# A change to a kernel

A Trainium2 kernel in raw Bass for eight cores. Each change is traced through the code before it is run; then its result is given, and at the end why.

## The inputs

From the reference program:

~~~python
kernel_name = 'mk_recurrent_d1_jaxref_2048_cb9241'
def setup_inputs(seed: int = 0):
    np.random.seed(seed)
    _w = jnp.asarray
    def _L0_attn_setup():
        import jax, jax.numpy as jnp
        import numpy as np
        B, L, DM, H, N = (4, 4096, 2048, 32, 128)
        HD = DM // H
        key = jax.random.key(seed)
        ks = jax.random.split(key, 6)
        x = jax.random.normal(ks[0], (B, L, DM), dtype=jnp.float32)
        Wx = jax.random.normal(ks[1], (DM, 2 * N + H), dtype=jnp.float32) * 0.02
        Wg = jax.random.normal(ks[2], (DM, DM), dtype=jnp.float32) * 0.02
        bg = jnp.zeros((DM,), dtype=jnp.float32)
        Wo = jax.random.normal(ks[3], (DM, DM), dtype=jnp.float32) * 0.02
        A = -1.0 + 0.1 * jax.random.normal(ks[4], (H, N), dtype=jnp.float32)
        Dp = jnp.ones((H,), dtype=jnp.float32)
        return {'x': x, 'Wx': Wx, 'Wg': Wg, 'bg': bg, 'Wo': Wo, 'A': A, 'Dp': Dp}
    _L0_attn_in = _L0_attn_setup()
    def _L0_ffn_setup():
        import jax, jax.numpy as jnp
        import numpy as np
        DIM = 2048
        INNER = 8192
        EPS_RMS = 1e-06
        EPS_Q = 1e-05
        def simple_rms_norm(x, dim):
            rms = jnp.sqrt(jnp.mean(x * x, axis=-1, keepdims=True) + EPS_RMS)
            return x / rms * dim ** (-0.5)
        def activation_quant(x):
            scale = 127.0 / jnp.clip(jnp.max(jnp.abs(x), axis=-1, keepdims=True), EPS_Q)
            return jnp.clip(jnp.round(x * scale), -128, 127) / scale
        def weight_quant(w):
            return jnp.sign(w) * jnp.mean(jnp.abs(w))
        def bit_linear(x, w, b, dim_in):
            x_norm = simple_rms_norm(x, dim_in)
            x_q = activation_quant(x_norm)
            w_q = weight_quant(w)
            return jnp.einsum('bsd,od->bso', x_q, w_q) + b
        key = jax.random.key(seed)
        k1, k2, k3, k4, k5 = jax.random.split(key, 5)
        bound1 = 1.0 / np.sqrt(DIM)
        bound2 = 1.0 / np.sqrt(INNER)
        return {'x': jax.random.normal(k1, (4, 2048, DIM), dtype=jnp.float32), 'w1': jax.random.uniform(k2, (INNER, DIM), jnp.float32, -bound1, bound1), 'b1': jax.random.uniform(k3, (INNER,), jnp.float32, -bound1, bound1), 'w2': jax.random.uniform(k4, (DIM, INNER), jnp.float32, -bound2, bound2), 'b2': jax.random.uniform(k5, (DIM,), jnp.float32, -bound2, bound2)}
    _L0_ffn_in = _L0_ffn_setup()
    _d = {
        "L0_attn_x": _L0_attn_in["x"],
        "L0_attn_Wx": _L0_attn_in["Wx"],
        "L0_attn_Wg": _L0_attn_in["Wg"],
        "L0_attn_bg": _L0_attn_in["bg"],
        "L0_attn_Wo": _L0_attn_in["Wo"],
        "L0_attn_A": _L0_attn_in["A"],
        "L0_attn_Dp": _L0_attn_in["Dp"],
        "L0_ffn_w1": _L0_ffn_in["w1"],
        "L0_ffn_b1": _L0_ffn_in["b1"],
        "L0_ffn_w2": _L0_ffn_in["w2"],
        "L0_ffn_b2": _L0_ffn_in["b2"],
    }
    _x0 = _d["L0_attn_x"]
    _d["L0_attn_x"] = jax.random.normal(jax.random.fold_in(jax.random.key(seed), 1), (4, 2048, 2048), dtype=_x0.dtype)
    del _x0
    return _d
~~~

## The kernel

This version passes the check below. Parts that the changes do not touch are left out, as marked.

~~~python
import numpy as np
import ml_dtypes
from contextlib import ExitStack
import concourse.bass as bass
import concourse.mybir as mybir
from concourse.bass_utils import run_bass_kernel_spmd
F32 = mybir.dt.float32
BF16 = mybir.dt.bfloat16
I32 = mybir.dt.int32
AF = mybir.ActivationFunctionType
ALU = mybir.AluOpType
AX = mybir.AxisListType
B_, T, D = 4, 2048, 2048
H, N, HD = 32, 128, 64
INNER = 8192
TOWN = 1024
NCORES = 8
SQD = float(np.sqrt(D))
MAGIC = 12582912.0
def build_program():
    nc = bass.Bass("TRN2", target_bir_lowering=False)
    def dram(name, shape, dt, kind="ExternalInput"):
        return nc.dram_tensor(name, shape, dt, kind=kind).ap()
    x_hbm = dram("x_sh", [T, D], F32)
    maskc_hbm = dram("maskc", [64, 1], F32)
    Wx_hbm = dram("Wx", [128, 16 * 320], F32)
    Wg_hbm = dram("Wg", [16, 128, 2048], F32)
    bgc_hbm = dram("bgc", [128, 16], F32)
    Wo_hbm = dram("Wo", [D, D], F32)
    At_hbm = dram("At", [N, H], F32)
    Dpc_hbm = dram("Dpc", [128, 16], F32)
    w1_hbm = dram("w1blk", [64, 128, 2048], F32)
    b1B_hbm = dram("b1B", [128, INNER], F32)
    w2_hbm = dram("w2blk", [64, 128, 2048], F32)
    b2B_hbm = dram("b2B", [128, D], F32)
    onehot_hbm = dram("onehot", [128, 95], F32)
    sel_hbm = dram("selst", [64, 16 * 128], BF16)
    bsel_hbm = dram("bsel", [64, H * 128], BF16)
    eyeb_hbm = dram("eyeb", [128, 128], BF16)
    out_hbm = dram("out", [TOWN, D], F32, "ExternalOutput")
    S1_hbm = dram("S1sc", [8, 16, 128, 512], F32, "Internal")
    S2_hbm = dram("S2sc", [24, 128, 512], F32, "Internal")
    s_hbm = dram("ssc", [32, 128, 512], F32, "Internal")
    al2_hbm = dram("al2sc", [1, 128], F32, "Internal")
    EARLY = [[(0, 0)], [(0, 1)], [(0, 2), (1, 0), (1, 1)], [(1, 2), (0, 3), (1, 3)],
             [(0, 4), (1, 4), (2, 0), (2, 1)], [(0, 5), (1, 5), (2, 2), (2, 3)],
             [(2, 4), (2, 5), (0, 6), (1, 6)], [(2, 6), (0, 7), (1, 7), (2, 7)]]
    NE = sum(len(tile) for tile in EARLY)
    GROUPS = [g for tile in EARLY for g in tile] + [(ib, t) for ib in range(3, 16) for t in range(8)]
    BLOCK_END = [max(n for n, g in enumerate(GROUPS) if g[0] == ib) + 1 for ib in range(16)]
    EVICT_MID = {2: (0,), 4: (4,), 5: (6,), 6: (10,), 7: (12,)}
    EVICT_END = {3: (2,), 5: (8,), 7: (14,)}
    EVICT_LAST = (16, 18, 20, 22)
    def early_groups(L):
        first = sum(len(g) for g in EARLY[:L])
        return range(first, first + len(EARLY[L]))
    def sign_of(n):
        return 4 * (n // 8 + 1) + (n % 8) // 2 if n % 2 == 0 and n // 8 < 15 else None
    def resum_of(n):
        return (n - 65) // 4 if n >= 65 and n % 4 == 1 else None
    def own_turn(n):
        return n - 32 if 32 <= n < 40 else None
    def other_factors_of(n):
        if n in (32, 36):
            return 8 + (n - 32) // 4
        return 10 + (n - 44) // 2 if 44 <= n < 56 and n % 2 == 0 else None
    def other_turn(n):
        return 8 + (n - 41) // 2 if 41 <= n < 56 and n % 2 else None
    def turn_of(n):
        return own_turn(n) if own_turn(n) is not None else other_turn(n)
    def proj_step(n):
        return n - 56 if 56 <= n < 60 else None
    U0 = 61
    def unit_of(n):
        return n - U0 if U0 <= n < U0 + 64 else None
    def weigh_of(n):
        return (n - U0 - 4) // 2 if n >= U0 + 4 and (n - U0) % 2 == 0 else None
    def ysum_of(n):
        return (n - U0 - 6) // 2 if n >= U0 + 6 and (n - U0) % 2 == 0 else None
    ROW_DVE = [0] + [2 * c for c in range(1, 16)]
    ROW_ACT = [0, 1, 3, 6, 8, 8, 10, 14, 18, 20, 22, 24, 24, 28, 32, 36]
    TURN_MID = {7: (0, 0), 8: (0, 2), 14: (1, 1), 15: (1, 3)}
    TURN_END = {7: (0, 1), 8: (0, 3), 13: (1, 0), 14: (1, 2)}
    def wo_ahead(t):
        return {2: range(0, 5), 3: range(7, 14), 4: range(16, 23), 5: range(25, 32)}.get(t, range(0))
    def wo_between(t, j):
        return {(2, 0): 5, (2, 2): 6, (3, 0): 14, (3, 2): 15, (4, 0): 23, (4, 2): 24}.get((t, j))
    WO_GELU = {(3, 1): (5, 6), (3, 3): (7, 8), (4, 1): (14, 15), (4, 3): (16, 17), (5, 1): (23, 24), (5, 3): (25, 26)}
    WO_SQUARE = {2: (0, 1), 3: (9, 10), 4: (18, 19), 5: (27, 28, 29, 30, 31)}
    WO_TURN = {(2, 3): (2, 3), (2, 7): (4,), (3, 1): (11,), (3, 3): (12,), (3, 7): (13,), (4, 1): (20,), (4, 3): (21,),
               (4, 7): (22,)}
    ORDER1 = [(q, True, False) for q in range(16)]
    for n in range(NE, 128):
        if sign_of(n) is not None:
            ORDER1.append((sign_of(n), True, True))
        if resum_of(n) is not None:
            ORDER1.append((resum_of(n), False, False))
    SIGNS1 = [sum(sg for _, sg, _ in ORDER1[:i + 1]) for i in range(len(ORDER1))]
    SUMS1 = [sum(sm for _, _, sm in ORDER1[:i + 1]) for i in range(len(ORDER1))]
    RESUMS1 = [sum(not sg for _, sg, _ in ORDER1[:i + 1]) for i in range(len(ORDER1))]
    PLACE1 = {q: i for i, (q, sg, _) in enumerate(ORDER1) if sg}
    REPLACE1 = {q: i for i, (q, sg, _) in enumerate(ORDER1) if not sg}
    ORDER2 = []
    for q in range(64):
        ORDER2.append((q, True, q < 48))
        if 16 <= q < 48 and q % 2:
            ORDER2.append((48 + (q - 16) // 2, False, True))
    SIGNS2 = [sum(s for _, s, _ in ORDER2[:i + 1]) for i in range(len(ORDER2))]
    SUMS2 = [sum(a for _, _, a in ORDER2[:i + 1]) for i in range(len(ORDER2))]
    PLACE2 = {q: i for i, (q, sign, _) in enumerate(ORDER2) if sign}
    LAST_SUM = max(i for i in range(len(ORDER2)) if ORDER2[i][2])
    def sums_upto(q):
        return [i for i in range(PLACE2[q] + 1) if ORDER2[i][2]]
    def f2_tile_end(db, t):
        return 8 * (16 * db + 15) + t + 1 if db < 3 else 8 * 60 + 4 * (t + 1)
    with ExitStack() as ctx:
        base = nc.sbuf_base
        base = (base + 31) // 32 * 32
        def sb(name, at, cols, dt):
            return nc.alloc_sbuf_tensor_at(name, [128, cols], dt, offset=base + at)
        KB = 1024
        ls = sb("ls", 0, 48, F32)
        magic = sb("magic", 192, 1, F32)
        qsm = sb("qsm", 256, 128, F32)
        eyeb = sb("eyeb_t", 768, 128, BF16)
        At = sb("At_t", 1024, 32, F32)
        Dpc = sb("Dpc_t", 1152, 16, F32)
        bgc = sb("bgc_t", 1216, 16, F32)
        onehot = sb("onehot_t", 1280, 95, F32)
        a1col = sb("a1col", 1664, 24, F32)
        alphas = sb("alphas", 1760, 4, F32)
        aw1 = sb("aw1", 206 * KB, 128, F32)
        onesf = sb("onesf", 206 * KB + 512, 128, F32)
        hs = sb("hs", 207 * KB + 512, 24, F32)
        maskc = sb("maskc_t", 207 * KB + 608, 1, F32)
        pexp = sb("pexp", 207 * KB + 640, 2, F32)
        bnb = sb("bnb", 207 * KB + 672, 24, F32)
        etmp = sb("etmp", 4 * KB, 512, F32)
        sl = [sb("sl0", 6 * KB, 16 * 512, BF16), sb("sl1", 118 * KB, 16 * 512, BF16),
              sb("sl2", 70 * KB, 16 * 512, BF16), sb("sl3", 86 * KB, 16 * 512, BF16)]
# ... lines 141 to 163 left out
        yfB = sb("yfB", 158 * KB, 16 * TOWN, BF16)
        b1B = sb("b1B_t", 6 * KB, INNER, F32)
        row = sb("row", 102 * KB, INNER, F32)
        k2c = [sb(f"k2c{i}", (134 + 2 * i) * KB, 1024, BF16) for i in range(4)]
        sqd = sb("sqd", 134 * KB, 2048, BF16)
        sev = [sb("sev0", 140 * KB, 512, F32), sb("sev1", 2 * KB, 512, F32), sb("sev2", 4 * KB, 512, F32)]
        WoB = [sb(f"WoB{i}", at * KB, 16 * 256, BF16) for i, at in enumerate((142, 150, 190, 198))]
        k2T = [sb(f"k2T{t}", at * KB, INNER, BF16) for t, at in enumerate((38, 54, 70, 86, 142, 158, 174, 190))]
# ... lines 172 to 181 left out
        pm = ctx.enter_context(nc.psum_tensor("pm", [128, 4096], F32))
        pmb = pm.bitcast(BF16)
        def S(name):
            return ctx.enter_context(nc.semaphore(name))
# ... lines 186 to 195 left out
        w1_in = [S(f"w1_in{i}") for i in range(3)]
        sgn1, abs1, f1_done = S("sgn1"), S("abs1"), S("f1_done")
        ev1_dve, ev1_act = S("ev1_dve"), S("ev1_act")
        s1_out = [S(f"s1_out{i}") for i in range(4)]
# ... lines 200 to 207 left out
        pg_done, pyb_done, gt_done, sf_done, yf_done = S("pg_done"), S("pyb_done"), S("gt_done"), S("sf_done"), S("yf_done")
        row_in = [S(f"row_in{i}") for i in range(4)]
        z_done, ge_done, sq2_done, mx_done = S("z_done"), S("ge_done"), S("sq2_done"), S("mx_done")
        hst, pw2_done = S("row_stat"), S("pw2_done")
        q1_done, q2_done, tp_done, tev_done = S("q1_done"), S("q2_done"), S("tp_done"), S("tev_done")
        wo_in = [S(f"wo_in{i}") for i in range(2)]
        wo_done, sev_done = S("wo_done"), S("sev_done")
        s_out = [S(f"s_out{i}") for i in range(3)]
        w2_in, w2p_in = [S(f"w2_in{i}") for i in range(3)], [S(f"w2p_in{i}") for i in range(3)]
        sgn2, abs2, f2_done = S("sgn2"), S("abs2"), S("f2_done")
# ... lines 218 to 228 left out
        def bank(b):
            return pm[:, b * 512:(b + 1) * 512]
        def bank_bf(b):
            return pmb[:, b * 1024:(b + 1) * 1024]
        def w2_ready(i):
            first = PLACE2[48]
            if i < first:
                return w2_in[i % 3], 16 * (i // 3 + 1)
            return w2p_in[i % 3], 16 * ((i - first) // 3 + 1)
        def s_place(v):
            return sin[v % 4] if v < 24 else sin8[v - 24]
        def x_place(v):
            return xin[v % 4] if v < 24 else xin8[v - 24] if v < 28 else xin[v - 28]
        def s_ready(v):
            return (s_in[v % 4], 16 * (v // 4 + 1)) if v < 24 else (s8_in[v - 24], 16)
        def x_ready(v):
            return (xf_in[v % 4], 16 * (v // 4 + 1)) if v < 24 else (x8_in[v - 24], 16)
        def wg_place(c):
            return c if c < 3 else (3, 4, 0)[c % 3]
        def wg_ready(c):
            return wg_in[c % 3], 16 * (c // 3 + 1)
        def gate_banks(c):
            return pm[:, 3072:4096] if c % 2 else pm[:, 0:1024]
        def spread_banks():
            return pm[:, 1024:2048]
        def sl_of(ib):
            return sl[ib] if ib < 4 else sl[ib % 2]
        def xl_ready(L):
            if L < 3:
                return xh_in[L], 16
            if L < 8:
                return xo_in[L % 3], 16 * (L // 3)
            return x_in[L % 2], 16 * ((L - 8) // 2 + 1)
        def x_tile(L):
            return xo[L % 3] if L < 8 else xt[L % 2]
        def normed_tile(L):
            return xno[L] if L < 8 else xnb[L % 2]
        def w1_ready(i):
            return w1_in[i % 3], 16 * (i // 3 + 1)
        def wo_place(p):
            return WoB[p] if p < 2 else WoB[2 + p % 2]
        def wo_bank(u):
            return bank((0, 1, 2, 3, 6, 7)[u % 6])
        def k2c_place(n):
            return k2c[n % 4] if n < 16 else k2c[n % 3]
        def by_chunks(dst, i, half):
            return dst.rearrange("p (k t) -> p k t", k=16)[:, 8 * half:8 * half + 8, i * 128:(i + 1) * 128]
        def src_bank(b):
            return bank_bf(b).rearrange("p (k t) -> p k t", k=8)
        @block.sync
        def _(e):
            def x_first(L):
                e.dma_start(out=xo[L][:], in_=x_hbm[TOWN + L * 128:TOWN + (L + 1) * 128, :]).then_inc(xh_in[L], 16)
            for i, (q, sign, summed) in enumerate(ORDER1):
                if i in (0, 2, 4):
                    x_first(i // 2)
                if i >= 3:
                    e.wait_ge(sgn1, SIGNS1[i - 3])
                    if SUMS1[i - 3]:
                        e.wait_ge(abs1, SUMS1[i - 3])
                    if RESUMS1[i - 3]:
                        e.wait_ge(resum1, RESUMS1[i - 3])
                e.dma_start(out=w1f[i % 3][:], in_=w1_hbm[q]).then_inc(w1_in[i % 3], 16)
            e.wait_ge(f1_done, 128)
            for i in range(4):
                e.wait_ge(s1_out[i], 16 * 32)
            e.wait_ge(sgn1, 64)
            e.wait_ge(abs1, 48)
            e.wait_ge(resum1, 16)
            for t in range(8):
                for c in range(4):
                    if t == 0:
                        e.dma_start(out=b1B[:, c * 2048:(c + 1) * 2048],
                                    in_=b1B_hbm[:, c * 2048:(c + 1) * 2048]).then_inc(row_in[c], 16)
                    else:
                        e.wait_ge(q2_done, 8 * (t - 1) + 2 * c + 2)
                    e.dma_start(out=row[:, c * 2048:(c + 1) * 2048].rearrange("p (b i) -> p b i", b=4),
                                in_=S1_hbm[t, 4 * c:4 * c + 4].rearrange("b p i -> p b i")).then_inc(row_in[c], 16)
            e.wait_ge(z_done, 32)
            def b2_load(db):
                e.dma_start(out=b2B[db % 2][:], in_=b2B_hbm[:, db * 512:(db + 1) * 512]).then_inc(b2_in[db % 2], 16)
            def final_loads(v):
                db, t = v // 8, v % 8
                if v in (8, 16):
                    e.wait_ge(fz_done, v)
                    b2_load(db + 1)
                if v == 0:
                    for i in range(8):
                        e.wait_ge(S2_out[i], 16 * 3)
                if db < 3:
                    if v >= 6:
                        e.wait_ge(o_out[v % 6], 16 * (v // 6))
                    e.dma_start(out=zb[v % 6][:], in_=S2_hbm[v]).then_inc(z_in[v % 6], 16)
                    if v >= 4:
                        e.wait_ge(ms_done, v - 3)
                elif v == 24:
                    e.wait_ge(sgn2, 64)
                e.dma_start(out=s_place(v)[:], in_=s_hbm[v]).then_inc(s_ready(v)[0], 16)
                if 4 <= v < 24:
                    e.wait_ge(ax_done, v - 3)
                if v == 28:
                    e.wait_ge(ax_done, 24)
                e.dma_start(out=x_place(v)[:],
                            in_=x_hbm[TOWN + t * 128:TOWN + (t + 1) * 128, db * 512:(db + 1) * 512]
                            ).then_inc(x_ready(v)[0], 16)
            def store_out(v):
                e.wait_ge(ax_done, v + 1)
                e.dma_start(out=out_hbm[(v % 8) * 128:(v % 8 + 1) * 128, (v // 8) * 512:(v // 8 + 1) * 512],
                            in_=zb[v % 6][:]).then_inc(o_out[v % 6], 16)
            for i in range(PLACE2[48]):
                if i >= 3:
                    e.wait_ge(sgn2, SIGNS2[i - 3])
                    e.wait_ge(abs2, SUMS2[i - 3])
                e.dma_start(out=w2f[i % 3][:], in_=w2_hbm[ORDER2[i][0]]).then_inc(w2_in[i % 3], 16)
                if i == 8:
                    e.wait_ge(q2_done, 64)
                    for j in range(3):
                        e.wait_ge(s_out[j], 16 * (11, 11, 10)[j])
                    b2_load(0)
                    b2_load(1)
            for v in range(32):
                final_loads(v)
                if v >= 3:
                    store_out(v - 3)
            for v in range(29, 32):
                store_out(v)
            for b in range(6):
                e.wait_ge(o_out[b], 16 * (6 if b < 2 else 5))
        @block.scalar
        def _(e):
            e.dma_start(out=eyeb[:], in_=eyeb_hbm).then_inc(eye_in, 16)
            def sign1(q):
                ib, i = q // 4, PLACE1[q]
                if q % 4 == 0 and ib >= 4:
                    e.wait_ge(f1_done, BLOCK_END[ib - 4 if ib < 6 else ib - 2])
                e.wait_ge(*w1_ready(i))
                e.activation(out=sl_of(ib)[:, (q % 4) * 2048:(q % 4 + 1) * 2048], in_=w1f[i % 3][:],
                             func=AF.Sign).then_inc(sgn1, 1)
            def resum(q):
                i = REPLACE1[q]
                e.wait_ge(*w1_ready(i))
                e.activation(out=w1f[i % 3][:], in_=w1f[i % 3][:], func=AF.Abs,
                             accum_out=aw1[:, q:q + 1]).then_inc(resum1, 1)
            def store1(n):
                ib, t = GROUPS[n]
                e.wait_ge((ev1_dve, ev1_act)[n % 2], n // 2 + 1)
                e.dma_start(out=S1_hbm[t, ib], in_=ev1[n % 4][:]).then_inc(s1_out[n % 4], 16)
            def evict1(n):
                if n % 2:
                    e.wait_ge(f1_done, n + 1)
                    if n >= 4:
                        e.wait_ge(s1_out[n % 4], 16 * (n // 4))
                    e.activation(out=ev1[n % 4][:], in_=bank(n % 4), func=AF.Copy).then_inc(ev1_act, 1)
                    store1(n - 1)
                    store1(n)
            def normed(L):
                o = 24 * (L % 2)
                e.wait_ge(nb_done, L + 1)
                if L >= 10:
                    e.wait_ge(tr_done, 2 * (L - 1))
                elif L >= 8:
                    e.wait_ge(v_done, 8)
                    e.wait_ge(xn_done, 8)
                e.activation(out=normed_tile(L)[:], in_=x_tile(L)[:], func=AF.Identity, scale=ls[:, o + 10:o + 11],
                             bias=ls[:, o + 12:o + 13]).then_inc(xn_done, 1)
            def evict_xn(L):
                if L == 0:
                    e.wait_ge(f1_done, max(BLOCK_END[2:4]))
                if L == 8:
                    e.wait_ge(tr_done, 16)
                e.wait_ge(tr_done, 2 * L + 1)
                e.activation(out=by_chunks(xnT_ow if L < 8 else xnT_ot, L % 8, 0), in_=src_bank(4),
                             func=AF.Copy).then_inc(evx_a, 1)
            def evict_odd(n):
                e.wait_ge(f1_done, n + 1)
                if n >= 4:
                    e.wait_ge(s1_out[n % 4], 16 * (n // 4))
                e.activation(out=ev1[n % 4][:], in_=bank(n % 4), func=AF.Copy).then_inc(ev1_act, 1)
            def evict_k1(L):
                for half in range(2):
                    e.wait_ge(trk_done, 2 * L + half + 1)
                    e.activation(out=by_chunks(k1T, L, half), in_=src_bank(6 + half), func=AF.Copy).then_inc(evk, 1)
# ... lines 411 to 428 left out
                if L == 5:
                    for dst, src in ((At[:], At_hbm), (Dpc[:], Dpc_hbm), (bgc[:], bgc_hbm), (onehot[:], onehot_hbm),
                                     (maskc[:64], maskc_hbm)):
                        e.dma_start(out=dst, in_=src).then_inc(const_in, 16)
            for n in early_groups(7):
                evict1(n)
            def project(p):
                idx = (2, 3, 0, 1)[p]
                c0 = idx * 512
                e.wait_ge(pB_done, p + 1)
                if p == 0:
                    e.wait_ge(xn_done, 16)
                e.activation(out=eB[:, c0:c0 + 512], in_=bank(6), func=AF.Exp).then_inc(eB_set, 1)
                e.wait_ge(pE_done, p + 1)
                if p >= 1:
                    e.wait_ge(lo_set, p)
                if idx < 2:
                    e.activation(out=etmp[:64], in_=bank(7)[:64], func=AF.Exp, bias=maskc[:64, 0:1]).then_inc(e_set, 1)
                else:
                    e.activation(out=etmp[:64], in_=bank(7)[:64], func=AF.Exp).then_inc(e_set, 1)
            def unit(r):
                h, d, a = r // 2, d_t[r % 6], a_t[r % 3]
                e.wait_ge(dm_done, r + 1)
                e.activation(out=d[:], in_=d[:], func=AF.Ln, bias=1.0).then_inc(ln_done, 1)
                e.wait_ge(ln_done, r + 1)
                if r >= 3:
                    e.wait_ge(sc_done, r - 2)
                e.activation(out=a[:], in_=d[:], func=AF.Exp, scale=At[:, h:h + 1]).then_inc(ex_done, 1)
                e.wait_ge(ex_done, r + 1)
                e.activation(out=d[:], in_=d[:], func=AF.Square).then_inc(dd_done, 1)
            for n in range(NE, 128):
                L, p, r = other_factors_of(n), proj_step(n), unit_of(n)
                if n == NE:
                    e.wait_ge(const_in, 16 * 5)
                if L is not None:
                    normed(L)
                if p is not None:
                    project(p)
                if r is not None:
                    unit(r)
                if sign_of(n) is not None:
                    sign1(sign_of(n))
                if resum_of(n) is not None:
                    resum(resum_of(n))
                if turn_of(n) is not None:
                    evict_xn(turn_of(n))
                evict1(n)
            def wo_evict(u):
                e.wait_ge(wo_done, u + 1)
                if u >= 3:
                    e.wait_ge(s_out[u % 3], 16 * (u // 3))
                e.activation(out=sev[u % 3][:], in_=wo_bank(u), func=AF.Copy).then_inc(sev_done, 1)
                e.wait_ge(sev_done, u + 1)
                p, t = u // 4, 2 * (u % 4)
                e.dma_start(out=s_hbm[8 * (p // 2) + t:8 * (p // 2) + t + 2, :, 256 * (p % 2):256 * (p % 2) + 256
                                      ].rearrange("t p c -> p t c"),
                            in_=sev[u % 3].rearrange("p (t c) -> p t c", t=2)).then_inc(s_out[u % 3], 16)
            def gelu(t, c):
                rc = row[:, c * 2048:(c + 1) * 2048]
                e.wait_ge(z_done, 4 * t + c + 1)
                e.activation(out=rc, in_=rc, func=AF.Gelu).then_inc(ge_done, 1)
            def square(t, c):
                n = 4 * t + c
                e.wait_ge(ge_done, n + 1)
                if n >= 1:
                    e.wait_ge(sq2_done, n)
                if c == 0 and t >= 1:
                    e.wait_ge(hst, 6 * t)
                if c == 0 and t >= 2:
                    e.wait_ge(tp_done, 8 * t)
                e.activation(out=k2T[t][:, 0:2048] if t < 2 else sqd[:], in_=row[:, c * 2048:(c + 1) * 2048],
                             func=AF.Square, accum_out=hs[:, c:c + 1]).then_inc(sq2_done, 1)
            def evict_k2(t, p):
                n = 8 * t + p
                if p == 0 and t == 4:
                    e.wait_ge(wo_done, 8)
                if p == 0 and t == 5:
                    e.wait_ge(wo_done, 32)
                e.wait_ge(tp_done, n + 1)
                e.activation(out=k2T[t][:, p * 1024:(p + 1) * 1024], in_=bank_bf(4 + n % 2), func=AF.Copy).then_inc(tev_done, 1)
            def row_step(j):
                t, i = j // 16, j % 16
                if i < 4:
                    gelu(t, i)
                elif i < 8:
                    square(t, i - 4)
                else:
                    evict_k2(t, i - 8)
            for c in range(16):
                e.wait_ge(pg_done, c + 1)
                e.activation(out=gate_banks(c), in_=gate_banks(c), func=AF.Sigmoid, bias=bgc[:, c:c + 1]).then_inc(gt_done, 1)
                for j in range(ROW_ACT[c - 1] if c else 0, ROW_ACT[c]):
                    row_step(j)
            for t in range(2, 8):
                for c in range(4):
                    if t > 2:
                        gelu(t, c)
                    for u in WO_GELU.get((t, c), ()):
                        wo_evict(u)
                for c in range(4):
                    square(t, c)
                if t == 7:
                    for q in range(2):
                        e.wait_ge(w2_in[q], 16)
                        e.activation(out=sg2[q][:], in_=w2f[q][:], func=AF.Sign).then_inc(sgn2, 1)
                for u in WO_SQUARE.get(t, ()):
                    wo_evict(u)
                if t >= 4:
                    e.wait_ge(hst, 6 * t + 6)
# ... lines 538 to 549 left out
            def silu(v):
                e.wait_ge(fz_done, v + 1)
                e.activation(out=zb[v % 6][:], in_=zb[v % 6][:], func=AF.Silu).then_inc(si_done, 1)
            for db in range(4):
# ... lines 554 to 564 left out
                if db < 3:
                    for t in range(1, 8, 2):
# ... lines 567 to 570 left out
                        else:
                            for i in range(2):
                                e.wait_ge(s_out[i], 16 * 11)
                        e.activation(out=zb8[v % 8][:], in_=bank(t), func=AF.Copy).then_inc(ev2_act, 1)
            for v in range(22, 32):
                silu(v)
        @block.vector
        def _(e):
            ns = 0
            e.memset(onesf[:], 1.0).then_inc(ones_set, 1)
            def abs_sum1(q):
                i = PLACE1[q]
                e.wait_ge(*w1_ready(i))
                e.reduce_sum(out=aw1[:, q:q + 1], in_=w1f[i % 3][:], axis=AX.X, apply_absolute_value=True).then_inc(abs1, 1)
            def evict1(n):
                if n % 2 == 0:
                    e.wait_ge(f1_done, n + 1)
                    if n >= 4:
                        e.wait_ge(s1_out[n % 4], 16 * (n // 4))
                    e.tensor_copy(ev1[n % 4][:], bank(n % 4)).then_inc(ev1_dve, 1)
            def evict_xn(L):
                e.wait_ge(tr_done, 2 * L + 2)
                if L == 0:
                    e.wait_ge(f1_done, max(BLOCK_END[2:4]))
                e.tensor_copy(by_chunks(xnT_ow if L < 8 else xnT_ot, L % 8, 1), src_bank(5)).then_inc(evx_d, 1)
            def moments(L):
                o = 24 * (L % 2)
                e.wait_ge(*xl_ready(L))
                for j in range(4):
                    e.bn_stats(out=bnb[:, 6 * j:6 * j + 6], in_=x_tile(L)[:, j * 512:(j + 1) * 512]).then_inc(bn_done, 1)
                e.wait_ge(bn_done, 5 * L + 4)
                if L >= 2:
                    e.wait_ge(xn_done, L - 1)
                e.bn_aggr(out=ls[:, o + 4:o + 6], in_=bnb[:]).then_inc(bn_done, 1)
                e.wait_ge(bn_done, 5 * L + 5)
            for L in range(8):
                o = 24 * (L % 2)
                def c_(i, w=1):
                    return ls[:, o + i:o + i + w]
# ... lines 610 to 645 left out
            def other_factors(L):
                o = 24 * (L % 2)
                moments(L)
                e.tensor_scalar(out=ls[:, o + 7:o + 8], in0=ls[:, o + 5:o + 6], scalar1=1e-5, scalar2=None,
                                op0=ALU.add).then_inc(pin_done, 1)
            def other_bias(L):
                o = 24 * (L % 2)
                e.wait_ge(pw_done, L + 1)
                e.scalar_tensor_tensor(out=ls[:, o + 12:o + 13], in0=ls[:, o + 4:o + 5], scalar=-1.0,
                                       in1=ls[:, o + 10:o + 11], op0=ALU.mult, op1=ALU.mult).then_inc(nb_done, 1)
            def project(p):
                idx = (2, 3, 0, 1)[p]
                c0 = idx * 512
                e.wait_ge(e_set, p + 1)
                e.tensor_copy(ehl[:64, c0:c0 + 512], etmp[:64]).then_inc(hi_set, 1)
                e.wait_ge(hi_set, p + 1)
                e.tensor_sub(ehl[32:64, c0:c0 + 512], etmp[32:64], ehl[32:64, c0:c0 + 512]).then_inc(lo_set, 1)
                if idx >= 2:
                    e.wait_ge(pC_done, p + 1)
                    e.tensor_copy(Cfm[:, p * 512:(p + 1) * 512], bank(6)).then_inc(C_set, 1)
            def product(r):
                if r == 0:
                    e.wait_ge(eB_set, 4)
                    e.wait_ge(pE_done, 4)
                if r >= 6:
                    if r % 2:
                        e.wait_ge(py_done, (r - 5) // 2)
                    else:
                        e.wait_ge(sc_done, r - 4)
                half = r % 2
                e.wait_ge(pu_done, r + 1)
                e.tensor_mul(d_t[r % 6][:], eB[:, half * TOWN:(half + 1) * TOWN], pm[:, 2048:3072]).then_inc(dm_done, 1)
            def scan(r):
                d = d_t[r % 6]
                e.wait_ge(ex_done, r + 1)
                e.wait_ge(dd_done, r + 1)
                if r % 2:
                    e.wait_ge(sc_done, r)
                e.tensor_tensor_scan(out=d[:], data0=a_t[r % 3][:], data1=d[:],
                                     initial=d_t[(r - 1) % 6][:, TOWN - 1:TOWN] if r % 2 else 0.0,
                                     op0=ALU.mult, op1=ALU.add).then_inc(sc_done, 1)
            def weigh(h):
                e.wait_ge(sc_done, 2 * h + 2)
                if h == 0:
                    e.wait_ge(C_set, 2)
                d = d_t[(2 * h + 1) % 6]
                e.tensor_mul(d[:], d[:], Cfm[:]).then_inc(yp_done, 1)
# ... lines 693 to 719 left out
            def z_step(t, c):
                rc = row[:, c * 2048:(c + 1) * 2048]
                e.wait_ge(row_in[c], 16 * (t + 2))
                e.scalar_tensor_tensor(out=rc, in0=rc, scalar=a1col[:, t:t + 1], in1=b1B[:, c * 2048:(c + 1) * 2048],
                                       op0=ALU.mult, op1=ALU.add).then_inc(z_done, 1)
            def largest(t, c):
                e.wait_ge(ge_done, 4 * t + c + 1)
                e.reduce_max(out=hs[:, 4 + c:5 + c], in_=row[:, c * 2048:(c + 1) * 2048], axis=AX.X,
                             apply_absolute_value=True).then_inc(mx_done, 1)
# ... lines 729 to 745 left out
            def rounding(t, c):
                rc = row[:, c * 2048:(c + 1) * 2048]
                if t >= 4 and c % 2:
                    e.wait_ge(q1a_done, 2 * (t - 4) + c // 2 + 1)
                else:
# ... lines 751 to 761 left out
            def row_step(j):
                t, i = j // 13, j % 13
                if i < 4:
                    z_step(t, i)
                elif i < 8:
                    largest(t, i - 4)
                elif i == 8:
                    row_factors(t)
                else:
                    rounding(t, i - 9)
            for c in range(16):
# ... lines 773 to 780 left out
                if c == 0:
# ... lines 782 to 784 left out
                    e.wait_ge(al_v, 2)
                for j in range(ROW_DVE[c - 1] if c else 0, ROW_DVE[c]):
                    row_step(j)
            for j in range(ROW_DVE[15], 13 * 8):
                row_step(j)
            done = 0
            for db in range(3):
# ... lines 792 to 800 left out
                for t in range(0, 8, 2):
# ... lines 802 to 805 left out
                    else:
                        for i in range(2):
                            e.wait_ge(s_out[i], 16 * 11)
                    e.tensor_copy(zb8[v % 8][:], bank(t)).then_inc(ev2_dve, 1)
            e.wait_ge(al2_in, 16)
# ... lines 811 to 815 left out
            def times_s(v):
                e.wait_ge(si_done, v + 1)
                e.wait_ge(*s_ready(v))
                e.tensor_mul(zb[v % 6][:], zb[v % 6][:], s_place(v)[:]).then_inc(ms_done, 1)
            def plus_x(v):
                e.wait_ge(ms_done, v + 1)
                e.wait_ge(*x_ready(v))
                e.tensor_add(zb[v % 6][:], zb[v % 6][:], x_place(v)[:]).then_inc(ax_done, 1)
# ... lines 824 to 843 left out
        def _(e):
            def group1(n):
                ib, t = GROUPS[n]
                if n >= 4:
                    e.wait_ge((ev1_dve, ev1_act)[n % 2], n // 2 - 1)
                if n < 32:
                    e.wait_ge(evk, 2 * (t + 1))
                for k in range(16):
                    if k % 4 == 0 and (n < NE or t == 0):
                        e.wait_ge(sgn1, 4 * ib + k // 4 + 1)
                    m = e.matmul(bank(n % 4), k1T[:, k * TOWN + t * 128:k * TOWN + (t + 1) * 128],
                                 sl_of(ib)[:, k * 512:(k + 1) * 512], start=(k == 0), stop=(k == 15))
                m.then_inc(f1_done, 1)
            def turn(L):
                e.wait_ge(xn_done, L + 1)
                for half in range(2):
                    if L >= 1:
                        e.wait_ge((evx_a, evx_d)[half], L)
                    for k in range(8 * half, 8 * half + 8):
                        m = e.transpose(bank_bf(4 + half)[:, (k % 8) * 128:(k % 8 + 1) * 128],
                                        normed_tile(L)[:, k * 128:(k + 1) * 128], eyeb[:])
                    m.then_inc(tr_done, 1)
# ... lines 866 to 900 left out
            def spread(r):
                h, half = r // 2, r % 2
                if r == 0:
                    e.wait_ge(lo_set, 4)
                    e.wait_ge(sel_in, 32)
                else:
                    e.wait_ge(dm_done, r)
                for tc in range(2):
                    m = e.matmul(bank(4 + tc), bsel[:64, h * 128:(h + 1) * 128],
                                 ehl[:64, half * TOWN + tc * 512:half * TOWN + (tc + 1) * 512], start=True, stop=True)
                m.then_inc(pu_done, 1)
            def y_sum(h):
                if h == 0:
                    e.wait_ge(eB_set, 4)
                    e.wait_ge(e_set, 4)
                e.wait_ge(yp_done, h + 1)
                for tc in range(2):
                    m = e.matmul(bank(6 + tc)[:64], onehot[:, 31 - h:95 - h],
                                 d_t[(2 * h + 1) % 6][:, tc * 512:(tc + 1) * 512], start=(h == 0), stop=(h == H - 1))
                m.then_inc(py_done, 1)
            def gate(c):
# ... lines 922 to 929 left out
                for k in range(16):
                    for tc in range(2):
                        m = e.matmul(gate_banks(c)[:, tc * 512:(tc + 1) * 512], WgB[wg_place(c)][:, k * 128:(k + 1) * 128],
                                     xnT_ow[:, k * TOWN + tc * 512:k * TOWN + (tc + 1) * 512],
                                     start=(k == 0), stop=(k == 15))
                    if k == 7 and c in TURN_MID:
                        turn_rows(*TURN_MID[c])
                m.then_inc(pg_done, 1)
# ... lines 938 to 945 left out
            def turn_rows(t, j):
                for n in (8 * t + 2 * j, 8 * t + 2 * j + 1):
                    e.wait_ge(q2_done, n + 1)
                    if n >= 2:
                        e.wait_ge(tev_done, n - 1)
                    if n == 0:
                        e.wait_ge(al_v, 2)
                    for k in range(8):
                        m = e.transpose(bank_bf(4 + n % 2)[:, k * 128:(k + 1) * 128], k2c_place(n)[:, k * 128:(k + 1) * 128],
                                        eyeb[:])
                    m.then_inc(tp_done, 1)
# ... lines 957 to 979 left out
            def wo_group(u):
# ... lines 981 to 983 left out
                if u % 4 == 0:
                    e.wait_ge(wo_in[p % 2], 16 * (p // 2 + 1))
                if u >= 6:
                    e.wait_ge(sev_done, u - 5)
                for h in range(2):
                    t = 2 * (u % 4) + h
                    for k in range(16):
                        m = e.matmul(wo_bank(u)[:, h * 256:(h + 1) * 256], yfB[:, k * TOWN + t * 128:k * TOWN + (t + 1) * 128],
                                     wo_place(p)[:, k * 256:(k + 1) * 256], start=(k == 0), stop=(k == 15))
                m.then_inc(wo_done, 1)
            for t in range(2, 8):
# ... lines 995 to 1000 left out
            def group2(q, t):
                db, g = q // 16, q % 16
                if q == 0:
                    e.wait_ge(tev_done, 64)
                    e.wait_ge(sev_done, 32)
                elif g == 0:
                    e.wait_ge((ev2_dve, ev2_act)[t % 2], 4 * (db - 1) + t // 2 + 1)
                for c in range(4):
                    ic = 4 * g + c
                    m = e.matmul(bank(t), k2T[t][:, ic * 128:(ic + 1) * 128], sg2[q % 4][:, c * 512:(c + 1) * 512],
                                 start=(ic == 0), stop=(ic == 63))
                m.then_inc(f2_done, 1)
# ... lines 1013 to 1021 left out
        def _(e):
            def x_load(L):
                r0 = TOWN + L * 128 if L < 8 else (L - 8) * 128
                e.dma_start(out=x_tile(L)[:], in_=x_hbm[r0:r0 + 128, :]).then_inc(xl_ready(L)[0], 16)
            e.memset(pexp[:], -0.5).then_inc(exp_set, 1)
            e.memset(magic[:], MAGIC).then_inc(magic_set, 1)
            for L in range(16):
                o = 24 * (L % 2)
                w = 2 if L < 8 else 1
                e.wait_ge(pin_done, 2 * (L + 1) if L < 8 else L + 9)
                if L == 0:
                    e.wait_ge(exp_set, 1)
                else:
                    e.wait_ge(pw_done, L)
                e.tensor_tensor(out=ls[:, o + 10:o + 10 + w], in0=ls[:, o + 7:o + 7 + w], in1=pexp[:, 0:w],
                                op=ALU.pow).then_inc(pw_done, 1)
                if 1 <= L <= 5:
                    e.wait_ge(v_done, L)
                    e.wait_ge(xn_done, L)
                    x_load(L + 2)
                elif L == 7:
                    e.wait_ge(v_done, 7)
                    e.wait_ge(xn_done, 7)
                    x_load(8)
                    e.wait_ge(v_done, 8)
                    e.wait_ge(xn_done, 8)
                    x_load(9)
                    e.wait_ge(k1_done, 8)
                    e.wait_ge(trk_done, 16)
                    e.dma_start(out=WxB[:], in_=Wx_hbm).then_inc(wx_in, 16)
                elif 8 <= L < 14:
                    e.wait_ge(xn_done, L + 1)
                    x_load(L + 2)
            e.wait_ge(tr_done, 32)
            e.wait_ge(xn_done, 16)
            e.dma_start(out=bsel[:64], in_=bsel_hbm).then_inc(sel_in, 16)
            e.dma_start(out=selst[:64], in_=sel_hbm).then_inc(sel_in, 16)
            def wg_load(c):
                e.dma_start(out=WgB[wg_place(c)][:], in_=Wg_hbm[c]).then_inc(wg_ready(c)[0], 16)
            e.wait_ge(pE_done, 4)
            wg_load(0)
            e.wait_ge(sc_done, 60)
            wg_load(1)
            e.wait_ge(py_done, 30)
            wg_load(2)
            e.wait_ge(yp_done, 32)
            for c in (3, 4):
                e.wait_ge(*wg_ready(c - 3))
                wg_load(c)
            def wo_load(p):
                if p >= 4:
                    e.wait_ge(wo_done, 4 * (p - 1))
                if p >= 2:
                    e.wait_ge(wo_in[p % 2], 16 * (p // 2))
                e.dma_start(out=wo_place(p).rearrange("p (k c) -> p k c", k=16),
                            in_=Wo_hbm[:, p * 256:(p + 1) * 256].rearrange("(k p) c -> p k c", p=128)
                            ).then_inc(wo_in[p % 2], 16)
            def row_power(t):
                e.wait_ge(hst, 6 * t + 3)
                if t >= 1:
                    e.wait_ge(pw2_done, t)
                e.tensor_tensor(out=hs[:, 10:11], in0=hs[:, 11:12], in1=pexp[:, 0:1], op=ALU.pow).then_inc(pw2_done, 1)
            for c in range(5, 16):
                e.wait_ge(pg_done, c - 2 if c >= 6 else 1)
                e.wait_ge(*wg_ready(c - 3))
                wg_load(c)
                if c == 6:
                    e.wait_ge(py_done, 32)
                    wo_load(0)
                    wo_load(1)
                if c in (8, 14):
                    row_power(0 if c == 8 else 1)
            e.wait_ge(pg_done, 16)
            e.wait_ge(pyb_done, 16)
            wo_load(2)
            wo_load(3)
            row_power(2)
            wo_load(4)
            row_power(3)
            wo_load(5)
            row_power(4)
            wo_load(6)
            wo_load(7)
            for t in range(5, 8):
                row_power(t)
            def spill(db):
                for t in range(8):
                    v = 8 * db + t
                    e.wait_ge((ev2_dve, ev2_act)[t % 2], 4 * db + t // 2 + 1)
                    e.dma_start(out=S2_hbm[v], in_=zb8[v % 8][:]).then_inc(S2_out[v % 8], 16)
            def w2_load(i):
                e.wait_ge(sgn2, SIGNS2[i - 3])
                e.wait_ge(abs2, SUMS2[i - 3])
                e.dma_start(out=w2f[i % 3][:], in_=w2_hbm[ORDER2[i][0]]).then_inc(w2p_in[i % 3], 16)
            spill(0)
            spill(1)
            for q in range(48, 51):
                w2_load(PLACE2[q])
            e.wait_ge(al2_v, 1)
            e.dma_start(out=al2_hbm.rearrange("o p -> p o"), in_=alphas[:, 1:2]).then_inc(al2_out, 16)
            e.wait_ge(al2_out, 16)
            e.dma_start(out=al2B[:], in_=al2_hbm.broadcast_to([128, 128])).then_inc(al2_in, 16)
            spill(2)
            for q in range(51, 64):
                w2_load(PLACE2[q])
    return nc
def host_inputs(full):
    x = np.asarray(full["L0_attn_x"], np.float32)
    Wx = np.asarray(full["L0_attn_Wx"], np.float32)
    WxP = np.concatenate([Wx[:, :N], Wx[:, 2 * N:], Wx[:, 2 * N:], Wx[:, N:2 * N]], axis=1)
    WxP = np.ascontiguousarray(WxP.reshape(16, 128, 320).transpose(1, 0, 2)).reshape(128, 16 * 320)
    Wg = np.asarray(full["L0_attn_Wg"], np.float32)
    Wgb = np.ascontiguousarray(Wg.reshape(16, 128, 16, 128).transpose(2, 1, 0, 3)).reshape(16, 128, 2048)
    bg = np.asarray(full["L0_attn_bg"], np.float32)
    Wo = np.ascontiguousarray(np.asarray(full["L0_attn_Wo"], np.float32))
    A = np.asarray(full["L0_attn_A"], np.float32)
    Dp = np.asarray(full["L0_attn_Dp"], np.float32)
    w1 = np.asarray(full["L0_ffn_w1"], np.float32)
    b1 = np.asarray(full["L0_ffn_b1"], np.float32)
    w2 = np.asarray(full["L0_ffn_w2"], np.float32)
    b2 = np.asarray(full["L0_ffn_b2"], np.float32)
    At = np.ascontiguousarray(A.T)
    Dpc = np.ascontiguousarray(np.repeat(Dp, HD).reshape(16, 128).T)
    bgc = np.ascontiguousarray(bg.reshape(16, 128).T)
    w1blk = np.ascontiguousarray(w1.reshape(16, 512, 4, 4, 128).transpose(0, 2, 4, 3, 1)).reshape(64, 128, 2048)
    w2blk = np.ascontiguousarray(w2.reshape(4, 512, 16, 4, 128).transpose(0, 2, 4, 3, 1)).reshape(64, 128, 2048)
    b1B = np.ascontiguousarray(np.broadcast_to(b1, (128, INNER)))
    b2B = np.ascontiguousarray(np.broadcast_to(b2, (128, D)))
    onehot = np.zeros((128, 95), np.float32)
    onehot[:, 31] = 1
    onehot[:, 63] = 1
    selst = np.zeros((64, 16, 128), ml_dtypes.bfloat16)
    for c in range(16):
        for p in range(128):
            h = (c * 128 + p) // HD
            selst[h, c, p] = 1
            selst[32 + h, c, p] = 1
    bsel = np.zeros((64, H, 128), ml_dtypes.bfloat16)
    for h in range(H):
        bsel[h, h, :] = 1
        bsel[32 + h, h, :] = 1
    eyeb = np.eye(128).astype(ml_dtypes.bfloat16)
    shared = dict(Wx=WxP, Wg=Wgb, bgc=bgc, Wo=Wo, At=At, Dpc=Dpc, w1blk=w1blk, b1B=b1B, w2blk=w2blk, b2B=b2B,
                  onehot=onehot, selst=selst.reshape(64, 16 * 128), bsel=bsel.reshape(64, H * 128), eyeb=eyeb)
    in_maps = []
    for c in range(NCORES):
        b, gg = c // 2, c % 2
        if gg == 1:
            xs = np.ascontiguousarray(x[b])
        else:
            xs = np.ascontiguousarray(
                np.concatenate([np.zeros((TOWN, D), np.float32), x[b, :TOWN]], axis=0))
        m = dict(shared)
        m["x_sh"] = xs
        m["maskc"] = np.full((64, 1), 0.0 if gg == 1 else -40.0, np.float32)
        in_maps.append(m)
    return in_maps
def assemble(results):
    out = np.empty((B_, T, D), np.float32)
    for c in range(NCORES):
        b, gg = c // 2, c % 2
        out[b, gg * TOWN:(gg + 1) * TOWN, :] = results[c]["out"]
    return out
def kernel(**inputs):
    in_maps = host_inputs(inputs)
    nc = build_program()
    res = run_bass_kernel_spmd(nc, in_maps, core_ids=list(range(NCORES)))
    return assemble(res.results)
~~~

## The check

Each version is built for the chip and then run in the instruction-level simulator with its race detector on. The run must end, and the outputs must be finite and agree with the reference within bounds. A version can fail by a data race, a semaphore race, a deadlock, NaN or inf, wrong values, a read of memory that it has not written, or a refusal by the build. The simulator fills memory that was never written with NaN and refuses most reads of bytes that still belong to an earlier tile.

## Change 1, to the kernel above

~~~diff
--- before.py
+++ after.py
@@ -26,7 +26,7 @@
     Wx_hbm = dram("Wx", [128, 16 * 320], F32)
     Wg_hbm = dram("Wg", [16, 128, 2048], F32)
     bgc_hbm = dram("bgc", [128, 16], F32)
-    Wo_hbm = dram("Wo", [D, D], F32)
+    Wo_hbm = dram("Wo", [8, 128, 16 * 256], F32)
     At_hbm = dram("At", [N, H], F32)
     Dpc_hbm = dram("Dpc", [128, 16], F32)
     w1_hbm = dram("w1blk", [64, 128, 2048], F32)
@@ -77,15 +77,16 @@
         return (n - U0 - 4) // 2 if n >= U0 + 4 and (n - U0) % 2 == 0 else None
     def ysum_of(n):
         return (n - U0 - 6) // 2 if n >= U0 + 6 and (n - U0) % 2 == 0 else None
-    ROW_DVE = [0] + [2 * c for c in range(1, 16)]
-    ROW_ACT = [0, 1, 3, 6, 8, 8, 10, 14, 18, 20, 22, 24, 24, 28, 32, 36]
+    ROW_DVE = [0, 1, 2, 4, 7, 10] + [2 * c for c in range(6, 16)]
+    ROW_ACT = [0, 1, 2, 3, 6, 8, 10, 14, 18, 20, 22, 24, 24, 28, 32, 36]
     TURN_MID = {7: (0, 0), 8: (0, 2), 14: (1, 1), 15: (1, 3)}
     TURN_END = {7: (0, 1), 8: (0, 3), 13: (1, 0), 14: (1, 2)}
     def wo_ahead(t):
         return {2: range(0, 5), 3: range(7, 14), 4: range(16, 23), 5: range(25, 32)}.get(t, range(0))
     def wo_between(t, j):
         return {(2, 0): 5, (2, 2): 6, (3, 0): 14, (3, 2): 15, (4, 0): 23, (4, 2): 24}.get((t, j))
-    WO_GELU = {(3, 1): (5, 6), (3, 3): (7, 8), (4, 1): (14, 15), (4, 3): (16, 17), (5, 1): (23, 24), (5, 3): (25, 26)}
+    WO_GELU = {(3, 0): (5,), (3, 1): (6,), (3, 2): (7,), (3, 3): (8,), (4, 0): (14,), (4, 1): (15,), (4, 2): (16,),
+               (4, 3): (17,), (5, 0): (23,), (5, 1): (24,), (5, 2): (25,), (5, 3): (26,)}
     WO_SQUARE = {2: (0, 1), 3: (9, 10), 4: (18, 19), 5: (27, 28, 29, 30, 31)}
     WO_TURN = {(2, 3): (2, 3), (2, 7): (4,), (3, 1): (11,), (3, 3): (12,), (3, 7): (13,), (4, 1): (20,), (4, 3): (21,),
                (4, 7): (22,)}
@@ -289,6 +290,11 @@
                     if RESUMS1[i - 3]:
                         e.wait_ge(resum1, RESUMS1[i - 3])
                 e.dma_start(out=w1f[i % 3][:], in_=w1_hbm[q]).then_inc(w1_in[i % 3], 16)
+            def b1_load(c):
+                e.dma_start(out=b1B[:, c * 2048:(c + 1) * 2048], in_=b1B_hbm[:, c * 2048:(c + 1) * 2048]).then_inc(row_in[c], 16)
+            e.wait_ge(f1_done, BLOCK_END[14])
+            b1_load(0)
+            b1_load(1)
             e.wait_ge(f1_done, 128)
             for i in range(4):
                 e.wait_ge(s1_out[i], 16 * 32)
@@ -297,10 +303,9 @@
             e.wait_ge(resum1, 16)
             for t in range(8):
                 for c in range(4):
-                    if t == 0:
-                        e.dma_start(out=b1B[:, c * 2048:(c + 1) * 2048],
-                                    in_=b1B_hbm[:, c * 2048:(c + 1) * 2048]).then_inc(row_in[c], 16)
-                    else:
+                    if t == 0 and c >= 2:
+                        b1_load(c)
+                    if t >= 1:
                         e.wait_ge(q2_done, 8 * (t - 1) + 2 * c + 2)
                     e.dma_start(out=row[:, c * 2048:(c + 1) * 2048].rearrange("p (b i) -> p b i", b=4),
                                 in_=S1_hbm[t, 4 * c:4 * c + 4].rearrange("b p i -> p b i")).then_inc(row_in[c], 16)
@@ -478,11 +483,6 @@
                 if u >= 3:
                     e.wait_ge(s_out[u % 3], 16 * (u // 3))
                 e.activation(out=sev[u % 3][:], in_=wo_bank(u), func=AF.Copy).then_inc(sev_done, 1)
-                e.wait_ge(sev_done, u + 1)
-                p, t = u // 4, 2 * (u % 4)
-                e.dma_start(out=s_hbm[8 * (p // 2) + t:8 * (p // 2) + t + 2, :, 256 * (p % 2):256 * (p % 2) + 256
-                                      ].rearrange("t p c -> p t c"),
-                            in_=sev[u % 3].rearrange("p (t c) -> p t c", t=2)).then_inc(s_out[u % 3], 16)
             def gelu(t, c):
                 rc = row[:, c * 2048:(c + 1) * 2048]
                 e.wait_ge(z_done, 4 * t + c + 1)
@@ -1073,9 +1073,13 @@
                     e.wait_ge(wo_done, 4 * (p - 1))
                 if p >= 2:
                     e.wait_ge(wo_in[p % 2], 16 * (p // 2))
-                e.dma_start(out=wo_place(p).rearrange("p (k c) -> p k c", k=16),
-                            in_=Wo_hbm[:, p * 256:(p + 1) * 256].rearrange("(k p) c -> p k c", p=128)
-                            ).then_inc(wo_in[p % 2], 16)
+                e.dma_start(out=wo_place(p)[:], in_=Wo_hbm[p]).then_inc(wo_in[p % 2], 16)
+            def s_store(u):
+                p, t = u // 4, 2 * (u % 4)
+                e.wait_ge(sev_done, u + 1)
+                e.dma_start(out=s_hbm[8 * (p // 2) + t:8 * (p // 2) + t + 2, :, 256 * (p % 2):256 * (p % 2) + 256
+                                      ].rearrange("t p c -> p t c"),
+                            in_=sev[u % 3].rearrange("p (t c) -> p t c", t=2)).then_inc(s_out[u % 3], 16)
             def row_power(t):
                 e.wait_ge(hst, 6 * t + 3)
                 if t >= 1:
@@ -1096,14 +1100,31 @@
             wo_load(2)
             wo_load(3)
             row_power(2)
+            for u in range(0, 5):
+                s_store(u)
             wo_load(4)
+            for u in range(5, 9):
+                s_store(u)
             row_power(3)
+            for u in range(9, 13):
+                s_store(u)
             wo_load(5)
+            for u in range(13, 18):
+                s_store(u)
             row_power(4)
+            for u in range(18, 20):
+                s_store(u)
             wo_load(6)
+            for u in range(20, 23):
+                s_store(u)
             wo_load(7)
-            for t in range(5, 8):
-                row_power(t)
+            for u in range(23, 27):
+                s_store(u)
+            row_power(5)
+            for u in range(27, 32):
+                s_store(u)
+            row_power(6)
+            row_power(7)
             def spill(db):
                 for t in range(8):
                     v = 8 * db + t
@@ -1133,7 +1154,8 @@
     Wg = np.asarray(full["L0_attn_Wg"], np.float32)
     Wgb = np.ascontiguousarray(Wg.reshape(16, 128, 16, 128).transpose(2, 1, 0, 3)).reshape(16, 128, 2048)
     bg = np.asarray(full["L0_attn_bg"], np.float32)
-    Wo = np.ascontiguousarray(np.asarray(full["L0_attn_Wo"], np.float32))
+    Wo = np.ascontiguousarray(np.asarray(full["L0_attn_Wo"], np.float32).reshape(16, 128, 8, 256).transpose(2, 1, 0, 3)
+                              ).reshape(8, 128, 16 * 256)
     A = np.asarray(full["L0_attn_A"], np.float32)
     Dp = np.asarray(full["L0_attn_Dp"], np.float32)
     w1 = np.asarray(full["L0_ffn_w1"], np.float32)
~~~

### Trace

1. Diff, hunk by hunk.
- `Wo_hbm` becomes `[8, 128, 4096]` F32.
- `ROW_DVE`, `ROW_ACT`: fewer row steps under gates 1 to 4.
- `WO_GELU`: one eviction per gelu instead of two after every second one.
- Sync: `b1_load(0)` and `b1_load(1)` move ahead to `f1_done >= BLOCK_END[14]`; c = 2, 3 stay in the row loop. Touches `b1B`, `row_in`.
- `wo_evict` on ScalarE loses its `sev_done` wait and its store.
- GpSimd: `wo_load` reads `Wo_hbm[p]`; new `s_store(u)`, placed among `wo_load` and `row_power`. Touches `sev`, `s_hbm`, `s_out`.
- Host: `Wo` permuted to blocks.

2. Layout of Wo. Formerly WoB partition p, column k*256+c held `Wo[k*128+p, P*256+c]` for panel P. The host now does `reshape(16,128,8,256).transpose(2,1,0,3)`, giving index [P, p, k, c] = `Wo[k*128+p, P*256+c]`. Source and destination are both [128, 4096]. The transfer casts F32 to BF16 and is issued from GpSimd, the one path that the Trainium skill's DMA page allows for a cast. Same bytes land; closed.

3. Early b1B. Columns 0..4095 F32 are 16 KB, at 6 to 22 KB, exactly `sl0` (6 KB + 16*512*2 bytes). Who still uses `sl0`? `sl_of(ib)` is `sl[0]` for ib = 0, 4, 6, ..., 14. NE = 24, so group (14, 7) is n = 24+88+7 = 119 and `BLOCK_END[14]` = 120. Groups 120..127 are ib = 15, in `sl1` at 118 KB. The last sign into `sl0`, q = 59, was read by group 112, which waited `sgn1` 60. PE matmuls complete in order, so `f1_done >= 120` covers every reader and, through `sgn1`, every writer. Columns 4096 up (22 to 38 KB) still wait for 128.

4. Could an unprinted buffer lie in 6 to 22 KB and be alive just then? Allocation lines 141 to 163 are left out. Unit buffers work from n = 61 while `sl0` is live, so they cannot share these bytes. Wg slots are refilled throughout the gates, while `b1B` is read by `z_step`, so a shared place would already break. Only something first written after group 119 and dead by 128 would matter; no printed line shows one.

5. Semaphore `row_in[c]`: the b1 load gives 16, the t = 0 row load 16, and `z_step(0, c)` waits 16*(0+2) = 32, both in full. The t = 1 load waits `q2_done` 2c+2, after that z step, and then 48 is required. No partial count satisfies a wait. Does the earlier sync wait hold up w1 traffic? It stands after the whole ORDER1 loop, whose loads are all issued by then; `f1_done` advances without it.

6. Row steps under gates. ScalarE new: c=1 step 0, c=2 step 1, c=3 step 2, c=4 steps 3..5, c=5 steps 6, 7; then the totals agree with before (8 at c=5). VectorE: c=1 step 0, c=2 step 1, c=3 steps 2, 3, c=4 steps 4..6, c=5 steps 7..9; total 10 as before. Producers: gelu(0,0) at c=1 needs z 0, done at VectorE c=1; gelu 1 at c=2 needs z 1 at c=2; gelu 2 at c=3 needs z 2 at c=3; gelu 3 at c=4 needs z 3, also at c=3. `largest` 0..2 at VectorE c=4 need `ge_done` 1..3, from ScalarE c=1..3; `largest` 3 at c=5 needs gelu 3 at c=4.

7. Does `row_factors(0)` at VectorE c=5 cycle, now that squares 2, 3 come at ScalarE c=5? They follow sigmoid(5), needing `pg_done` 6, which depends on gate banks freed from earlier gates. The power comes from GpSimd at c=8, which waits `pg_done` 6 and `wg_ready(5)`. ScalarE c=6 then waits for `turn_rows(0,0)` in gate 7, fed by rounding(0,0), still in c=5. The bodies of `gate` and `row_factors` are partly left out; the printed order has no loop.

8. New store order against `wo_evict`. Evict u waits for store u-3. Evictions stay in sequence: t=2 0,1 then 2,3,4; t=3 5..8, 9,10, 11..13; t=4 14..17, 18,19, 20..22; t=5 23..26, 27..31. GpSimd issues 0..4 after `row_power(2)`. Evict 3 needs store 0, which needs only `sev_done` 1. `row_power(2)` needs the t=2 squares, which precede evict 0.

9. Is there a cycle at `wo_load(4)`, which waits `wo_done` 12? Group 11 needs `sev_done` 6, that is evict 5 after gelu(3,0), needing store 2, already issued. Evicts 6 and 7 need stores 3 and 4; evict 8 needs store 5, issued right after `wo_load(4)`. Closed. `row_power(3)` follows store 8; the t=3 squares follow evict 8. Evicts 9, 10, 11 need 6, 7, 8; evict 12 needs 9, issued after `row_power(3)`, whose power the t=3 roundings need anyway.

10. `wo_load(5)` waits 16: group 15 follows `turn_rows(3,2)` and needs `sev_done` 10. Evict 13 needs store 10, evicts 14 and 15 need 11 and 12, all issued before; evict 16 needs 13, issued after the load. Stores 13..17 then precede `row_power(4)`, and evict 17 precedes the t=4 squares. ScalarE's `hst` wait at t=4 comes after evicts 18, 19, needing 15, 16.

11. `wo_load(6)` waits `wo_done` 20: group 19 needs `sev_done` 14. Group 24, in panel 6, sits between turns of t=4; its load is issued before stores 20..22, so evict 22 at (4,7) can be reached. `wo_load(7)` waits 24; group 23 needs `sev_done` 18. Evicts 23..26 need 20..23. At t=5, evicts 27, 28, 29 need 24, 25, 26, issued before `row_power(5)`; evict 30 needs 27, issued after it, and that power needs only squares finished before evict 27. Row powers 6 and 7 come last, after store 31, before their rows need them. No cycle.

12. Data side of the stores. `s_store(u)` waits `sev_done` u+1, which also covers the removed ScalarE wait. Store u+3 is issued only after evict u+3 waited out store u, so each `s_out` has one transfer in flight; the skill's warning about two DMAs on one semaphore is met. Totals 11, 11, 10 match sync's waits. Banks are refilled under `sev_done` u-5, unaffected. SBUF and DRAM are legal for a GpSimd DMA.

13. Weighing. No fault found. The riskiest new access is the early b1B write over `sl0`, closed by `e.wait_ge(f1_done, BLOCK_END[14])`; next is the GpSimd order, traced without a cycle. The residual doubt lies in left-out allocations and bodies. The forecast is a pass.

Verdict before the run: it passes the check (chance of passing: 88 in 100).

### Result

The version passed the check. It also gave the right result on a Trainium2 chip.

## Why change 1 passed

A near version deadlocked:

~~~text
DeadlockException: Deadlock detected!
simulate(): machine quiescent with 5 timeline(s) still parked — deadlock:
  Core 0: ACT waits for PE, PE waits for PL, PL waits for ACT.
  Core 0: ACT is stuck at I-2426 (EventSemaphore, just before kernel.py:508): tp_done (Sem182) is 38 and must be >= 39. PE I-10096 (Matmult, kernel.py:954) would add 1, but comes 43 instructions after I-10053, where PE is stuck; 25 more instructions would add to it.
  Core 0: PE is stuck at I-10053 (EventSemaphore, just before kernel.py:991): wo_in0 (Sem184) is 48 and must be >= 64. PL I-12941 (DMACopy, kernel.py:1076) would add 16, but comes 4 instructions after I-12937, where PL is stuck.
[cut]
~~~

From that version to this one:

~~~diff
--- before.py
+++ after.py
@@ -1107,17 +1107,17 @@
                 s_store(u)
             row_power(3)
-            for u in range(9, 14):
+            for u in range(9, 13):
                 s_store(u)
             wo_load(5)
-            for u in range(14, 18):
+            for u in range(13, 18):
                 s_store(u)
             row_power(4)
-            for u in range(18, 23):
+            for u in range(18, 20):
                 s_store(u)
             wo_load(6)
-            for u in range(23, 25):
+            for u in range(20, 23):
                 s_store(u)
             wo_load(7)
-            for u in range(25, 27):
+            for u in range(23, 27):
                 s_store(u)
             row_power(5)
~~~

The riskiest part is GpSimd's new queue order. ScalarE's `wo_evict(u)` waits for store u-3, TensorE's group u waits `sev_done` u-5, and `wo_load(p)` waits `wo_done` 4*(p-1), so a store placed behind the wrong wait closes a ring.

The line that keeps it right is `for u in range(20, 23): s_store(u)` standing after `wo_load(6)`. In the near version `range(18, 23)` stood before that load. The message shows `wo_in0` at 48 where 64 is needed: `wo_load(6)` had not been issued, so group 24 could not start. TensorE therefore never reached the last two transposes of t=4, `turn_rows(4, 3)`, and ScalarE waited in `evict_k2(4, 6)`: `tp_done` 38, needed 39 (8*4+6+1). `WO_TURN` gives `(4, 7): (22,)`, so evict 22 comes after that. GpSimd's own wait is not printed in the part shown, but the message says that PL waits for ACT, four instructions before the load's DMACopy. The code puts there `sev_done` 23 in `s_store(22)`, with the store's own DMA and the load's two waits between.

Here stores 18 and 19 precede `wo_load(6)`. Its wait, `wo_done` 20, needs `sev_done` 14 for group 19, already reached. The rule, that a queue's wait blocks everything behind it, comes from the code with the message.

The trace in hindsight. The forecast was right. Step 11 decided it: it placed group 24 between the t=4 turns and saw that the load of panel 6 is issued before store 22, which is where the near version broke. Steps 8 to 10 close the earlier windows.

The 48 of step 5 stands too: `z_step(t, c)` waits `16 * (t + 2)`, so t = 1 does need 48.

Step 4 rested on left-out allocations, step 7 on partly left-out bodies. The pass settles both as far as the check reaches: no race or stale read over `sl0`, and no loop in the row steps. The chip run gave the right result too.

To carry over. When stores move to another engine's in-order queue, set each store's wait against every load and power issued behind it, and check that the eviction it waits for does not itself need one of those.
